# First hand-synchronised version of the whole GNN layer: pre-norm, projection table, looped edge phase with one-hot scatter in PSUM, and node update

A Trainium2 kernel in raw Bass, reviewed for correctness before it was run.

## The reference

~~~python
import numpy as np
import jax
import jax.numpy as jnp
def _softmax(x, axis=-1):
    return jax.nn.softmax(x, axis=axis)
def _gelu(x):
    return jax.nn.gelu(x, approximate=True)
def _silu(x):
    return jax.nn.silu(x)
def _sigmoid(x):
    return jax.nn.sigmoid(x)
def _layernorm(x, axis=-1, eps=1e-05):
    m = jnp.mean(x, axis=axis, keepdims=True)
    v = jnp.var(x, axis=axis, keepdims=True)
    return (x - m) / jnp.sqrt(v + eps)
def _scatter_add(tgt, idx, src, axis=0):
    return tgt.at[idx].add(src)
def _segment_sum(src, seg, n):
    return jax.ops.segment_sum(src, seg, n)
kernel_name = 'mk_gnn_preln_d1_gnn_r32_bc9a25'
def setup_inputs(seed: int=0):
    np.random.seed(seed)
    _w = jnp.asarray
    def _rec_inputs():
        import jax
        import jax.numpy as jnp
        _gk = jax.random.key(seed)
        x = -0.0005121 + 1.001 * jax.random.normal(jax.random.fold_in(_gk, 1), (3125, 64), jnp.float32)
        _s = jax.random.randint(jax.random.fold_in(_gk, 2), (25000,), 0, 3125, jnp.int32)
        _d = jax.random.randint(jax.random.fold_in(_gk, 3), (25000,), 0, 3125, jnp.int32)
        _loop = jnp.arange(3125, dtype=jnp.int32)
        src = jnp.concatenate([_s, _d, _loop])
        dst = jnp.concatenate([_d, _s, _loop])
        _o = jnp.argsort(dst, stable=True)
        src = src[_o]
        dst = dst[_o]
        edge_attr_64 = 0.000189758 + 1.00013 * jax.random.normal(jax.random.fold_in(_gk, 12), (53125, 64), jnp.float32)
        return (x, src, dst, edge_attr_64)
    x, src, dst, edge_attr_64 = _rec_inputs()
    def _L0_gnn_setup():
        import jax, jax.numpy as jnp
        import numpy as np
        N_NODES = 50000
        N_EDGES = 25000
        IN_NODE = 64
        IN_EDGE = 64
        HIDDEN = 128
        OUT_NODE = 64
        def _linear_params(key, fan_in, fan_out):
            k1, k2 = jax.random.split(key)
            bound = 1.0 / np.sqrt(fan_in)
            W = jax.random.uniform(k1, (fan_out, fan_in), jnp.float32, -bound, bound)
            b = jax.random.uniform(k2, (fan_out,), jnp.float32, -bound, bound)
            return (W, b)
        key = jax.random.key(seed)
        ks = jax.random.split(key, 10)
        src_node_features = jax.random.normal(ks[0], (N_NODES, IN_NODE), jnp.float32)
        edge_index = jax.random.randint(ks[1], (2, N_EDGES), 0, N_NODES, dtype=jnp.int32).astype(jnp.int64)
        edge_attr = jax.random.normal(ks[2], (N_EDGES, IN_EDGE), jnp.float32)
        u = jax.random.normal(ks[3], (1, 16), jnp.float32)
        batch = jnp.zeros((N_NODES,), jnp.int64)
        W1a, b1a = _linear_params(ks[4], IN_NODE + IN_EDGE, HIDDEN)
        W1b, b1b = _linear_params(ks[5], HIDDEN, OUT_NODE)
        W2a, b2a = _linear_params(ks[6], IN_NODE + OUT_NODE, HIDDEN)
        W2b, b2b = _linear_params(ks[7], HIDDEN, OUT_NODE)
        Wr, br = _linear_params(ks[8], OUT_NODE + IN_NODE, OUT_NODE)
        return {'src_node_features': src_node_features, 'edge_index': edge_index, 'edge_attr': edge_attr, 'u': u, 'batch': batch, 'W1a': W1a, 'b1a': b1a, 'W1b': W1b, 'b1b': b1b, 'W2a': W2a, 'b2a': b2a, 'W2b': W2b, 'b2b': b2b, 'Wr': Wr, 'br': br}
    _L0_gnn_all = _L0_gnn_setup()
    _L0_gnn_in = {k: v for k, v in _L0_gnn_all.items() if k in ('u', 'W1a', 'b1a', 'W1b', 'b1b', 'W2a', 'b2a', 'W2b', 'b2b', 'Wr', 'br')}
    del _L0_gnn_all
    return {'x': x, 'src': src, 'dst': dst, 'edge_attr_64': edge_attr_64, 'L0_gnn_u': _L0_gnn_in['u'], 'L0_gnn_W1a': _L0_gnn_in['W1a'], 'L0_gnn_b1a': _L0_gnn_in['b1a'], 'L0_gnn_W1b': _L0_gnn_in['W1b'], 'L0_gnn_b1b': _L0_gnn_in['b1b'], 'L0_gnn_W2a': _L0_gnn_in['W2a'], 'L0_gnn_b2a': _L0_gnn_in['b2a'], 'L0_gnn_W2b': _L0_gnn_in['W2b'], 'L0_gnn_b2b': _L0_gnn_in['b2b'], 'L0_gnn_Wr': _L0_gnn_in['Wr'], 'L0_gnn_br': _L0_gnn_in['br']}
def reference(x, src, dst, edge_attr_64, L0_gnn_u, L0_gnn_W1a, L0_gnn_b1a, L0_gnn_W1b, L0_gnn_b1b, L0_gnn_W2a, L0_gnn_b2a, L0_gnn_W2b, L0_gnn_b2b, L0_gnn_Wr, L0_gnn_br):
    import jax
    import jax.numpy as jnp
    def _L0_gnn_ref(src_node_features, edge_index, edge_attr, u, batch, W1a, b1a, W1b, b1b, W2a, b2a, W2b, b2b, Wr, br):
        import jax, jax.numpy as jnp
        import numpy as np
        N_NODES = 50000
        N_EDGES = 25000
        IN_NODE = 64
        IN_EDGE = 64
        HIDDEN = 128
        OUT_NODE = 64
        def _linear_params(key, fan_in, fan_out):
            k1, k2 = jax.random.split(key)
            bound = 1.0 / np.sqrt(fan_in)
            W = jax.random.uniform(k1, (fan_out, fan_in), jnp.float32, -bound, bound)
            b = jax.random.uniform(k2, (fan_out,), jnp.float32, -bound, bound)
            return (W, b)
        n_nodes = src_node_features.shape[0]
        row, col = (edge_index[0], edge_index[1])
        msg = jnp.concatenate([src_node_features[col], edge_attr], axis=1)
        h = jax.nn.relu(msg @ W1a.T + b1a)
        h = h @ W1b.T + b1b
        sums = jax.ops.segment_sum(h, row, num_segments=n_nodes)
        counts = jax.ops.segment_sum(jnp.ones((h.shape[0],), h.dtype), row, num_segments=n_nodes)
        agg = sums / jnp.maximum(counts, 1.0)[:, None]
        z = jnp.concatenate([src_node_features, agg], axis=1)
        z = jax.nn.relu(z @ W2a.T + b2a)
        z = z @ W2b.T + b2b
        out = jnp.concatenate([z, src_node_features], axis=1) @ Wr.T + br
        return out
    edge_index = jnp.stack([src, dst])
    batch0 = jnp.zeros((3125,), jnp.int32)
    h = jnp.maximum(_layernorm(x, axis=-1), 0.0)
    x = x + _L0_gnn_ref(h, edge_index, edge_attr_64, L0_gnn_u, batch0, L0_gnn_W1a, L0_gnn_b1a, L0_gnn_W1b, L0_gnn_b1b, L0_gnn_W2a, L0_gnn_b2a, L0_gnn_W2b, L0_gnn_b2b, L0_gnn_Wr, L0_gnn_br)
    return x
_drawn_inputs = setup_inputs
def setup_inputs(seed=0):
    import zlib
    import numpy as np
    out = dict(_drawn_inputs(seed))
    spreads = {}
    factors = {'edge_attr_64': 8.0,
     'L0_gnn_W1a': 8.0,
     'L0_gnn_b1a': 31.231,
     'L0_gnn_W1b': 8.0,
     'L0_gnn_b1b': 60.644,
     'L0_gnn_b2a': 28.118,
     'L0_gnn_b2b': 11.325,
     'L0_gnn_br': 4.42}
    for name, (base, spread) in spreads.items():
        noise = np.random.default_rng([zlib.crc32(name.encode()), seed]).standard_normal(out[name].shape)
        drawn = base * np.exp(spread * noise) if base else spread * noise
        out[name] = jnp.asarray(drawn.astype(out[name].dtype))
    for name, factor in factors.items():
        out[name] = (out[name] * factor).astype(out[name].dtype)
    return out
~~~

## The kernel

A first version; none has passed the check yet.

The kernel normalises the nodes once, projects them through the node half of W1a and stores that table in DRAM. Each edge then needs only a row gather by `dst` plus a matmul on its own attributes. Messages are summed by `src` through one-hot matmuls that stay resident in four PSUM banks for all 416 edge tiles. An extra message column carries the edge count. Five engine programs with explicit semaphores and per-engine loops over 52 groups overlap loads, gathers and matmuls, and a final pass over 25 node blocks applies the update MLP, the output layer and the residual.

~~~python
import concourse.bass as bass
from concourse import mybir
from contextlib import ExitStack
def gnn_layer(nc, x, src, dst, edge_attr, W1a, b1a, W1b, b1b, W2a, b2a, W2b, b2b, Wr, br, out):
    f32, i32 = mybir.dt.float32, mybir.dt.int32
    ALU, ACT, AX = mybir.AluOpType, mybir.ActivationFunctionType, mybir.AxisListType
    N, D = x.shape
    E = src.shape[0]
    HID = W1a.shape[0]
    NB = 25
    BN = N // NB
    K = 8
    GE = 128 * K
    NG = (E + GE - 1) // GE
    LAST = E - (NG - 1) * GE
    LP, LR = LAST // K, LAST % K
    MW = D + 1
    PER_BANK = 7
    NBANK = (NB + PER_BANK - 1) // PER_BANK
    EPS = 1e-5
    with ExitStack() as ctx:
        def sb(name, shape, dt=f32):
            return ctx.enter_context(nc.sbuf_tensor(name, shape, dt))
        def ps(name, shape, dt=f32):
            return ctx.enter_context(nc.psum_tensor(name, shape, dt))
        def sem(name):
            return ctx.enter_context(nc.semaphore(name))
        ident = sb("ident", [128, 128])
        ones_row = sb("ones_row", [1, 128])
        node_row = sb("node_row", [128, NB * BN])
        rec_mark = sb("rec_mark", [128, 1])
        w1a_in = sb("w1a_in", [HID, 2 * D])
        w1b_in = sb("w1b_in", [D, HID])
        w2a_in = sb("w2a_in", [HID, 2 * D])
        w2b_in = sb("w2b_in", [D, HID])
        wr_in = sb("wr_in", [D, 2 * D])
        w1aT = sb("w1aT", [2 * D, HID])
        weT = sb("weT", [D, HID])
        w1bT = sb("w1bT", [HID, D])
        w2aT = sb("w2aT", [2 * D, HID])
        w2bT = sb("w2bT", [HID, D])
        wrzT = sb("wrzT", [D, D])
        wrhT = sb("wrhT", [D, D])
        b1a_row = sb("b1a_row", [1, HID])
        b1b_row = sb("b1b_row", [1, D])
        br_row = sb("br_row", [1, D])
        b1b_all = sb("b1b_all", [128, D])
        br_all = sb("br_all", [128, D])
        b2a_col = sb("b2a_col", [HID, 1])
        b2b_col = sb("b2b_col", [D, 1])
        xs = sb("xs", [BN, NB, D])
        h_agg = sb("h_agg", [BN, NB, 2 * D])
        xc = sb("xc", [BN, NB, D])
        xsq = sb("xsq", [BN, NB, D])
        stat = sb("stat", [BN, 4, NB])
        hT = sb("hT", [D, NB, BN])
        proj = sb("proj", [BN, 2, HID])
        sums = sb("sums", [BN, NB, MW])
        cnt = sb("cnt", [BN, 3, NB])
        catT = sb("catT", [2 * D, 2, BN])
        z1T = sb("z1T", [HID, BN])
        zT = sb("zT", [D, BN])
        ot = sb("ot", [BN, NB, D])
        proj_dram = nc.dram_tensor("proj_dram", (N, HID), f32, kind="Internal").ap()
        idx_i = sb("idx_i", [NG, 2, GE], i32)
        idx_f = sb("idx_f", [NG, 2, GE])
        srcL = sb("srcL", [128, NG, K])
        dstL = sb("dstL", [128, NG, K], i32)
        srcq = sb("srcq", [128, NG, K])
        mark = sb("mark", [128, NG, K])
        ea = sb("ea", [128, 2, K, D])
        dst_now = sb("dst_now", [128, K], i32)
        pg = sb("pg", [128, K, HID])
        eaT = sb("eaT", [D, 128])
        rT = sb("rT", [HID, 128])
        msg = sb("msg", [128, MW])
        onehot = sb("onehot", [128, NB, BN])
        acc = ps("acc", [128, NBANK, 512])
        pA = ps("pA", [128, 512])
        pB = ps("pB", [128, 512])
        pC = ps("pC", [128, 512])
        pD = ps("pD", [128, 512])
        def acc_of(b):
            c = (b % PER_BANK) * MW
            return acc[0:BN, b // PER_BANK, c:c + MW]
        s_w = sem("weights_loaded")
        s_x = sem("x_loaded")
        s_idx = sem("indices_loaded")
        s_pad = sem("pads_set")
        s_id = sem("identity_made")
        s_iota = sem("node_row_made")
        s_v = sem("vector_step")
        s_a = sem("scalar_step")
        s_tr = sem("pe_transposed")
        s_ev = sem("vector_evacuated")
        s_proj = sem("projection_made")
        s_pe_ev = sem("projection_evacuated")
        s_pst = [sem("projection_stored_0"), sem("projection_stored_1")]
        s_ea = [sem("edges_loaded_0"), sem("edges_loaded_1")]
        s_stage = sem("indices_staged")
        s_g = [sem(f"rows_gathered_{k}") for k in range(K)]
        s_eT = sem("edges_transposed")
        s_eTe = sem("edges_T_evacuated")
        s_h = sem("hidden_made")
        s_r = sem("hidden_relu")
        s_m = sem("message_made")
        s_me = sem("message_evacuated")
        s_used = sem("tile_accumulated")
        s_sum = sem("sums_evacuated")
        s_cat = sem("mean_made")
        s_ct = sem("cat_transposed")
        s_cte = sem("cat_evacuated")
        s_z1 = sem("z1_made")
        s_z1e = sem("z1_relu")
        s_z = sem("z_made")
        s_ze = sem("z_biased")
        s_o = sem("out_made")
        s_oe = sem("out_added")
        s_out = sem("out_stored")
        s_gate = sem("passed")
        NW = 12
        block = ctx.enter_context(nc.Block())
        @block.sync
        def _(sp):
            sp.wait_ge(s_pad, 1)
            for n, a in enumerate((src, dst)):
                sp.dma_start(idx_i[0:NG - 1, n, :], a[0:(NG - 1) * GE].rearrange("(g e) -> g e", e=GE)).then_inc(s_idx, 16)
                sp.dma_start(idx_i[NG - 1:NG, n, 0:LAST], a[(NG - 1) * GE:E].rearrange("(g e) -> g e", g=1)).then_inc(s_idx, 16)
            sp.dma_start(xs[:], x.rearrange("(b p) f -> p b f", p=BN)).then_inc(s_x, 16)
            for t, a in ((w1a_in, W1a), (w1b_in, W1b), (w2a_in, W2a), (w2b_in, W2b), (wr_in, Wr)):
                sp.dma_start(t[:], a).then_inc(s_w, 16)
            for t, a in ((b1a_row, b1a), (b1b_row, b1b), (br_row, br)):
                sp.dma_start(t[:], a.rearrange("(o n) -> o n", o=1)).then_inc(s_w, 16)
            for t, a in ((b1b_all, b1b), (br_all, br)):
                sp.dma_start(t[:], a.rearrange("(o n) -> o n", o=1).to_broadcast((128, D))).then_inc(s_w, 16)
            for t, a in ((b2a_col, b2a), (b2b_col, b2b)):
                sp.dma_start(t[:], a.rearrange("(n o) -> n o", o=1)).then_inc(s_w, 16)
            for b in range(NB):
                sp.wait_ge(s_pe_ev, b + 1)
                sp.dma_start(proj_dram[b * BN:(b + 1) * BN, :], proj[:, b % 2, :]).then_inc(s_pst[b % 2], 16)
            for g in range(2):
                sp.dma_start(ea[:, g, :, :], edge_attr[g * GE:(g + 1) * GE, :].rearrange("(p k) f -> p k f", k=K)).then_inc(s_ea[g], 16)
            def load(g, slot):
                sp.wait_ge(s_used, g * K - K)
                sp.dma_start(ea[:, slot, :, :], edge_attr[bass.ds(g * GE, GE), :].rearrange("(p k) f -> p k f", k=K)).then_inc(s_ea[slot], 16)
            with sp.Fori(1, NG // 2 - 1) as i:
                load(i * 2, 0)
                load(i * 2 + 1, 1)
            load(NG - 2, 0)
            sp.wait_ge(s_used, (NG - 2) * K)
            g0 = (NG - 1) * GE
            sp.dma_start(ea[0:LP, 1, :, :], edge_attr[g0:g0 + LP * K, :].rearrange("(p k) f -> p k f", k=K)).then_inc(s_ea[1], 16)
            sp.dma_start(ea[LP:LP + 1, 1, 0:LR, :], edge_attr[g0 + LP * K:E, :].rearrange("(p k) f -> p k f", k=LR)).then_inc(s_ea[1], 16)
            sp.wait_ge(s_oe, NB)
            sp.dma_start(out.rearrange("(b p) f -> p b f", p=BN), ot[:]).then_inc(s_out, 16)
            sp.wait_ge(s_out, 16)
        @block.gpsimd
        def _(pool):
            nc.gpsimd.memset(idx_i[:, 0, :], NB * BN)
            nc.gpsimd.memset(idx_i[:, 1, :], N - 1).then_inc(s_pad, 1)
            nc.gpsimd.memset(ident[:], 0.0).then_inc(s_id, 1)
            pool.wait_ge(s_id, 1)
            nc.gpsimd.affine_select(out=ident[:], in_=ident[:], compare_op=ALU.not_equal, fill=1.0, base=0,
                                    pattern=[[-1, 128]], channel_multiplier=1).then_inc(s_id, 1)
            nc.gpsimd.iota(node_row[:], pattern=[[1, NB * BN]], base=0, channel_multiplier=0,
                           allow_small_or_imprecise_dtypes=True).then_inc(s_iota, 1)
            nc.gpsimd.iota(rec_mark[:], pattern=[[0, 1]], base=1, channel_multiplier=1,
                           allow_small_or_imprecise_dtypes=True).then_inc(s_iota, 1)
            nc.gpsimd.memset(ones_row[:], 1.0).then_inc(s_iota, 1)
            pool.wait_ge(s_pst[0], 16 * ((NB + 1) // 2))
            pool.wait_ge(s_pst[1], 16 * (NB // 2))
            with pool.Fori(0, NG) as g:
                pool.wait_ge(s_stage, g + 1)
                pool.sem_inc(s_gate, 1)
                for k in range(K):
                    pool.indirect_dma_start(out=pg[:, k, :], out_offset=None, in_=proj_dram,
                                            in_offset=bass.IndirectOffsetOnAxis(ap=dst_now[:, k:k + 1], axis=0)
                                            ).then_inc(s_g[k], 16)
        @block.vector
        def _(dve):
            done = [0]
            def link(ins):
                done[0] += 1
                ins.then_inc(s_v, 1)
                dve.wait_ge(s_v, done[0])
            V = nc.vector
            dve.wait_ge(s_x, 16)
            bc = (BN, NB, D)
            link(V.tensor_reduce(stat[:, 0, :], xs[:], axis=AX.X, op=ALU.add))
            link(V.tensor_scalar(stat[:, 0, :], stat[:, 0, :], 1.0 / D, None, ALU.mult))
            link(V.tensor_tensor(xc[:], xs[:], stat[:, 0, :].unsqueeze(2).to_broadcast(bc), ALU.subtract))
            link(V.tensor_tensor(xsq[:], xc[:], xc[:], ALU.mult))
            link(V.tensor_reduce(stat[:, 1, :], xsq[:], axis=AX.X, op=ALU.add))
            link(V.tensor_scalar(stat[:, 1, :], stat[:, 1, :], 1.0 / D, EPS, ALU.mult, ALU.add))
            dve.wait_ge(s_a, 1)
            link(V.reciprocal(stat[:, 3, :], stat[:, 2, :]))
            link(V.tensor_tensor(xc[:], xc[:], stat[:, 3, :].unsqueeze(2).to_broadcast(bc), ALU.mult))
            link(V.tensor_scalar(h_agg[:, :, 0:D], xc[:], 0.0, None, ALU.max))
            dve.wait_ge(s_idx, 64)
            link(V.tensor_copy(idx_f[:], idx_i[:]))
            for n, (dst_t, src_p) in enumerate(((w1aT, pA[0:2 * D, 0:HID]), (weT, pB[0:D, 0:HID]), (w1bT, pC[0:HID, 0:D]),
                                                (w2aT, pD[0:2 * D, 0:HID]), (w2bT, pA[0:HID, 0:D]), (wrzT, pB[0:D, 0:D]),
                                                (wrhT, pC[0:D, 0:D]))):
                dve.wait_ge(s_tr, n + 1)
                V.tensor_copy(dst_t[:], src_p).then_inc(s_ev, 1)
            n = 7
            for k in range(K):
                for m, dst_t in enumerate((srcL, dstL)):
                    dve.wait_ge(s_tr, n + 1)
                    V.tensor_copy(dst_t[:, :, k], (pA, pB)[m][:, 0:NG]).then_inc(s_ev, 1)
                    n += 1
            for b in range(NB):
                dve.wait_ge(s_tr, n + 1)
                V.tensor_copy(hT[:, b, :], (pC, pD)[b % 2][0:D, 0:BN]).then_inc(s_ev, 1)
                n += 1
            dve.wait_ge(s_ev, n)
            MAGIC = 1.5 * 2 ** 23
            link(V.tensor_scalar(srcq[:], srcL[:], 1.0 / BN, 0.5 / BN - 0.5, ALU.mult, ALU.add))
            link(V.tensor_scalar(srcq[:], srcq[:], MAGIC, -MAGIC, ALU.add, ALU.add))
            link(V.scalar_tensor_tensor(mark[:], srcq[:], -float(BN), srcL[:], ALU.mult, ALU.add))
            link(V.tensor_scalar(mark[:], mark[:], 1.0, None, ALU.add))
            dve.wait_ge(s_iota, 2)
            link(V.reciprocal(rec_mark[:], rec_mark[:]))
            for b in range(NB):
                dve.wait_ge(s_proj, b + 1)
                if b >= 2:
                    dve.wait_ge(s_pst[b % 2], 16 * (b // 2))
                V.tensor_copy(proj[:, b % 2, :], (pA, pB)[b % 2][0:BN, 0:HID]).then_inc(s_pe_ev, 1)
            def group(g, first):
                if not first:
                    for k in range(K):
                        dve.wait_ge(s_g[k], g * 16)
                V.tensor_copy(dst_now[:], dstL[:, bass.ds(g, 1), :].rearrange("p a k -> p (a k)")).then_inc(s_stage, 1)
                for k in range(K):
                    dve.wait_ge(s_eT, g * K + k + 1)
                    V.tensor_copy(eaT[:], pA[0:D, 0:128]).then_inc(s_eTe, 1)
                    if k or not first:
                        dve.wait_ge(s_used, g * K + k)
                    V.tensor_scalar(onehot[:].rearrange("p b n -> p (b n)"), node_row[:],
                                    srcL[:, bass.ds(g, 1), k], None, ALU.is_equal)
                    V.tensor_copy(msg[:, D:MW], mark[:, bass.ds(g, 1), k])
                    dve.wait_ge(s_m, g * K + k + 1)
                    V.tensor_tensor(msg[:, 0:D], pC[:, 0:D], b1b_all[:], ALU.add).then_inc(s_me, 1)
            group(0, True)
            with dve.Fori(1, NG) as g:
                group(g, False)
            dve.wait_ge(s_used, NG * K)
            for b in range(NB):
                ins = V.tensor_copy(sums[:, b, :], acc_of(b))
            link(ins)
            link(V.tensor_scalar(cnt[:, 0, :], sums[:, :, D], rec_mark[0:BN, :], 1.0, ALU.mult, ALU.max))
            link(V.reciprocal(cnt[:, 1, :], cnt[:, 0, :]))
            V.tensor_tensor(h_agg[:, :, D:2 * D], sums[:, :, 0:D], cnt[:, 1, :].unsqueeze(2).to_broadcast(bc),
                            ALU.mult).then_inc(s_cat, 1)
            for b in range(NB):
                dve.wait_ge(s_ct, b + 1)
                V.tensor_copy(catT[:, b % 2, :], (pA, pB)[b % 2][0:2 * D, 0:BN]).then_inc(s_cte, 1)
                dve.wait_ge(s_z, b + 1)
                V.tensor_scalar(zT[:], pD[0:D, 0:BN], b2b_col[:], None, ALU.add).then_inc(s_ze, 1)
                dve.wait_ge(s_o, b + 1)
                link(V.tensor_tensor(ot[:, b, :], pC[0:BN, 0:D], xs[:, b, :], ALU.add))
                V.tensor_tensor(ot[:, b, :], ot[:, b, :], br_all[0:BN, :], ALU.add).then_inc(s_oe, 1)
        @block.scalar
        def _(act):
            A = nc.scalar
            act.wait_ge(s_v, 6)
            A.activation(stat[:, 2, :], stat[:, 1, :], ACT.Sqrt).then_inc(s_a, 1)
            with act.Fori(0, NG) as g:
                for k in range(K):
                    act.wait_ge(s_h, g * K + k + 1)
                    A.activation(rT[:], pB[:, 0:128], ACT.Relu).then_inc(s_r, 1)
            for b in range(NB):
                act.wait_ge(s_z1, b + 1)
                A.activation(z1T[:], pA[0:HID, 256:256 + BN], ACT.Relu, bias=b2a_col[:]).then_inc(s_z1e, 1)
        @block.tensor
        def _(pe):
            T = nc.tensor
            pe.wait_ge(s_w, 16 * NW)
            pe.wait_ge(s_id, 2)
            jobs = [(pA[0:2 * D, 0:HID], w1a_in[:]), (pB[0:D, 0:HID], w1a_in[:, D:2 * D]), (pC[0:HID, 0:D], w1b_in[:]),
                    (pD[0:2 * D, 0:HID], w2a_in[:]), (pA[0:HID, 0:D], w2b_in[:]), (pB[0:D, 0:D], wr_in[:, 0:D]),
                    (pC[0:D, 0:D], wr_in[:, D:2 * D])]
            for n, (o, a) in enumerate(jobs):
                if n >= 4:
                    pe.wait_ge(s_ev, n - 3)
                T.transpose(o, a, ident[0:a.shape[0], 0:a.shape[0]]).then_inc(s_tr, 1)
            n = 7
            pe.wait_ge(s_v, 10)
            pe.wait_ge(s_ev, 7)
            for k in range(K):
                for m in range(2):
                    if k:
                        pe.wait_ge(s_ev, n - 1)
                    T.transpose((pA, pB)[m][:, 0:NG], idx_f[:, m, :].rearrange("g (p k) -> g k p", k=K)[:, k, :],
                                ident[0:NG, 0:NG]).then_inc(s_tr, 1)
                    n += 1
            for b in range(NB):
                if b >= 2:
                    pe.wait_ge(s_ev, n - 1)
                T.transpose((pC, pD)[b % 2][0:D, 0:BN], h_agg[:, b, 0:D], ident[0:BN, 0:BN]).then_inc(s_tr, 1)
                n += 1
            pe.wait_ge(s_ev, n)
            pe.wait_ge(s_iota, 3)
            for b in range(NB):
                if b >= 2:
                    pe.wait_ge(s_pe_ev, b - 1)
                o = (pA, pB)[b % 2][0:BN, 0:HID]
                T.matmul(o, hT[:, b, :], w1aT[0:D, :], start=True, stop=False)
                T.matmul(o, ones_row[:, 0:BN], b1a_row[:], start=False, stop=True).then_inc(s_proj, 1)
            pe.wait_ge(s_pe_ev, NB)
            def group(g, slot, first):
                pe.wait_ge(s_ea[slot], ea_count(g, slot))
                pe.sem_inc(s_gate, 1)
                for k in range(K):
                    t = g * K + k
                    T.transpose(pA[0:D, 0:128], ea[:, slot, k, :], ident[:]).then_inc(s_eT, 1)
                    pe.wait_ge(s_g[k], g * 16 + 16)
                    T.matmul(pB[:, 0:128], pg[:, k, :], ident[:], start=True, stop=False)
                    pe.wait_ge(s_eTe, t + 1)
                    T.matmul(pB[:, 0:128], weT[:], eaT[:], start=False, stop=True).then_inc(s_h, 1)
                    pe.wait_ge(s_r, t + 1)
                    T.matmul(pC[:, 0:D], rT[:], w1bT[:], start=True, stop=True).then_inc(s_m, 1)
                    pe.wait_ge(s_me, t + 1)
                    for b in range(NB):
                        last = T.matmul(acc_of(b), onehot[:, b, :], msg[:], start=(first and k == 0 and b % PER_BANK == 0),
                                        stop=False, skip_group_check=True)
                    last.then_inc(s_used, 1)
            def ea_count(g, slot):
                return g * 8 + (16 if slot == 0 else 8)
            group(0, 0, True)
            group(1, 1, False)
            with pe.Fori(1, NG // 2 - 1) as i:
                group(i * 2, 0, False)
                group(i * 2 + 1, 1, False)
            group(NG - 2, 0, False)
            pe.wait_ge(s_ea[1], (NG // 2 + 1) * 16)
            group(NG - 1, 1, False)
            pe.wait_ge(s_cat, 1)
            for b in range(NB):
                if b >= 2:
                    pe.wait_ge(s_oe, b - 1)
                T.transpose((pA, pB)[b % 2][0:2 * D, 0:BN], h_agg[:, b, :], ident[0:BN, 0:BN]).then_inc(s_ct, 1)
                pe.wait_ge(s_cte, b + 1)
                T.matmul(pA[0:HID, 256:256 + BN], w2aT[:], catT[:, b % 2, :], start=True, stop=True).then_inc(s_z1, 1)
                pe.wait_ge(s_z1e, b + 1)
                T.matmul(pD[0:D, 0:BN], w2bT[:], z1T[:], start=True, stop=True).then_inc(s_z, 1)
                pe.wait_ge(s_ze, b + 1)
                T.matmul(pC[0:BN, 0:D], zT[:], wrzT[:], start=True, stop=False)
                T.matmul(pC[0:BN, 0:D], hT[:, b, :], wrhT[:], start=False, stop=True).then_inc(s_o, 1)
_INS = ['x', 'src', 'dst', 'edge_attr_64'] + ['L0_gnn_' + w for w in ('W1a', 'b1a', 'W1b', 'b1b', 'W2a', 'b2a', 'W2b', 'b2b', 'Wr', 'br')]
def kernel(**inputs):
    import numpy as np
    import concourse.bacc as bacc
    from concourse.bass_utils import run_bass_kernel_spmd
    nc = bacc.Bacc("TRN2", target_bir_lowering=False, num_devices=1)
    arrays, args = {}, []
    for name in _INS:
        a = np.ascontiguousarray(inputs[name])
        arrays[f"in_{name}"] = a
        args.append(nc.dram_tensor(f"in_{name}", a.shape, mybir.dt.from_np(a.dtype), kind="ExternalInput").ap())
    args.append(nc.dram_tensor("out_0", inputs['x'].shape, mybir.dt.float32, kind="ExternalOutput").ap())
    gnn_layer(nc, *args)
    r = run_bass_kernel_spmd(nc, [arrays], core_ids=[0])
    return r.results[0]["out_0"]
~~~

## The check

The check is the build for the chip, then a run in the instruction-level simulator with its race detector on. The run must end, and the outputs must be finite and agree with the reference within bounds. The ways it can end:

A. it passes
B. a data race: two accesses to the same memory (SBUF, PSUM or DRAM) that nothing orders, a PSUM bank conflict among them
C. a semaphore race: a wait that different increments can meet, or an increment or clear that is not ordered with a wait and can change what the wait sees
D. deadlock or hang: instructions wait on each other for ever, whether the build finds the cycle, the simulator stops, or the run times out
E. NaN or inf turns up in an output or on the way
F. wrong values: finite, but they differ from the reference by more than the check allows
G. a read of memory that was never written or still holds another tile's data, or an access out of bounds
H. the build refuses the kernel: no space, an operand or instruction that the hardware rules do not allow, or a check of the builder such as low-precision accumulation
I. the chip stops the program with an error

## The review, before the run

The sizes are N=3125, E=53125, NB=25, BN=125, GE=1024 and NG=52. The last group holds 901 edges, so LP=112 and LR=5.

**PSUM accumulators.** `acc` takes four banks and `pA`..`pD` one each, eight in all. Seven blocks of 65 columns use 455 of 512. `start` is set only for b=0, 7, 14, 21 of the first tile. The Trainium skill's PSUM page says such a matmul clears the bits of the whole bank on each quadrant it writes. 125 partitions round up to all four quadrants, so the other blocks overwrite and later tiles add. DVE reads `acc` only after `dve.wait_ge(s_used, NG * K)`.

**Edge buffers.** `load` waits for `s_used >= (g-1)*8`, which means groups through g-2 are finished, and g-2 owned that slot. `ea_count` gives 16(j+1) for group 2j and for group 2j+1. The last group adds two DMAs to 400, and PE waits for 27*16 = 432. The loop covers groups 2..49; 50 and 51 follow it. Lanes beyond the last edge keep finite data from group 49, and their `src` of 3125 matches no one-hot column.

**Gather.** `dst_now` is rewritten after every `s_g[k] >= g*16`. `pg` has no wait of its own. `s_stage` for group g follows DVE's wait on `s_m` for the last tile of g-1, and that matmul comes after PE's read of `pg`, so the chain holds. The `proj_dram` stores are waited for in full, 13*16 and 12*16.

**Tile chain.**
- `pA`/`eaT`: `s_eT`, `s_eTe`.
- `pB`/`rT`: `s_h`, `s_r`.
- `pC`/`msg`: `s_m`, `s_me`.
- `onehot` and the mark column: rewritten after `s_used >= t`.

No cycle appears: DVE stages indices before it waits for any tile of that group. Several places attach the increment only to the last of several instructions on one engine (one-hot, mark and message; 25 matmuls; two pad memsets). These need only in-order completion.

**Setup.** There are 12 weight DMAs and NW=12. The tenth `link` is the index cast, matching `pe.wait_ge(s_v, 10)`. Jobs number 7+16+25 = 48, and `s_ev >= n-1` frees the bank used two jobs earlier. The bias tiles that DVE and ACT read reach them through PE's `s_w` wait and then `s_tr` or `s_z1`.

**Final pass.** `pA` holds both the transpose and z1. PE writes z1 after `s_cte` and writes `pA` again after `s_z1e`. `pC` is rewritten after `s_ze` of the next block, which follows the linked read. `catT` alternates slots; `zT` and `z1T` are rewritten only after PE's next increment.

**Layout and values.** Index element p*8+k of group g matches `"(p k) f -> p k f"`. Gathering by `dst` and summing by `src` matches `row, col`. Rounding for the mark sees q±0.496, far from a tie, provided each ALU step is fp32, as the VectorE page states. The count column is c(p+1) times a rounded 1/(p+1), so its error is negligible. The weight transposes and the residual agree with the reference.

**Initialisation and space.** `idx_i` is padded before its loads, and SP waits on `s_pad`. Tensors total roughly 125 KB per partition. DVE instructions have at most one PSUM tensor input.

**Least trusted.** The scalar operand `srcL[:, bass.ds(g, 1), k]` puts a runtime address in a per-partition scalar. The indirect gather's offsets were instead staged in `dst_now`, so a builder refusal is conceivable. `s_gate` is incremented by PE and Pool without mutual order, but nothing waits on it. The wait for 416 inside the last group follows the 432 wait, so it cannot be met ambiguously. Register pressure in the unrolled PE loop is a smaller build risk.

Chances: A 68%, B 6%, C 4%, D 4%, E 2%, F 5%, G 2%, H 8%, I 1%.

Forecast: A

## The result

The version passed the check.

## Why

The run shows that the build, the race detector and the comparison with the reference all accepted this version. It does not show which line mattered. What follows rests on reading the code, and every "slip" is not run.

**Resident sums in PSUM.** `start=(first and k == 0 and b % PER_BANK == 0)` sets the flag for only four matmuls, one per bank of `acc`. A start clears the written-bits of the whole bank, so the bank's other blocks (six, or three in the last bank) find clear bits and overwrite, and later tiles add. Had every block started in the first tile, each start would have cleared the bits of the blocks before it. Their second tile would then have replaced the first tile's sums: finite, wrong values.

**Edge slots.** `load` holds its refills with `sp.wait_ge(s_used, g * K - K)`, so groups 0 to g-2 are done, and g-2 was the slot's last owner. One group less, `(g - 2) * K`, would have let the DMA write rows that PE could still be transposing.

The last group needs two DMAs. Odd groups 1 to 49 give 25 × 16 = 400 on `s_ea[1]`, and the two DMAs bring it to 432. PE waits for `(NG // 2 + 1) * 16` = 432 first. With only the 416 inside `group`, increments from both DMAs could have met the wait before either had landed in full.

**Gather.** Two buffers must be free before the next group's gather.
- `dst_now` is rewritten only after `dve.wait_ge(s_g[k], g * 16)` for all eight `k`.
- `pg` is covered indirectly. DVE's copy that raises `s_stage` follows its `s_m` wait for the previous group's last tile, and that matmul follows PE's last read of `pg`. Staging a group's indices earlier, say beside the previous group's first tile, would have broken this.

**Projection table.** `dve.wait_ge(s_pst[b % 2], 16 * (b // 2))` keeps a `proj` half until its earlier store has landed. Pool waits for 13 × 16 and 12 × 16 before the first gather, so the whole table is in DRAM.

**One-hot and message.** DVE rewrites both after `dve.wait_ge(s_used, g * K + k)`, which counts all earlier tiles. `s_me` sits on the last of the three DVE writes and relies on in-order completion.

**Counts.** The offset in `0.5 / BN - 0.5` keeps the value to be rounded within 0.496 of the wanted integer. Without the `0.5 / BN`, node 125 would give exactly 0.5. That rounds to even, to 0, and makes its mark 126 instead of 1.

**Padding.** Missing lanes carry `src` 3125, which equals no value in `node_row` (0 to 3124), and `dst` 3124, a valid row. Their attributes are finite rows left from group 49. SP's `s_pad` wait puts the memsets before the index loads.

**Final pass.** z1 shares bank `pA` with the even blocks' transposes. `s_cte` ends DVE's read before z1 is written, and `s_z1e` ends ScalarE's read before the next write.

The evidence does not settle the margin to the error bound, nor behaviour under other engine timings beyond what the waits enforce.

## On a chip

The Trainium skill's ScalarE page gives sqrt a loose generation budget and a measured worst case of 58 ULP on [1,2). The simulator pass leaves open how the runtime-addressed scalar operand `srcL[:, bass.ds(g, 1), k]` behaves on the chip; nothing shown bears on that.

## The review in hindsight

The forecast was right. Two of the steps it rests on are the count of `s_ea[1]` to 432 across the two tail DMAs, and the indirect release of `pg`: "`s_stage` for group g follows DVE's wait on `s_m` for the last tile of g-1". The first is closed by an explicit wait for the full sum. The second has no direct wait beside the reuse and is closed by a chain of waits and engine program order.

There are two small gaps. The review says that the `proj_dram` stores are waited for in full, but never checks the reuse of the two `proj` halves; `dve.wait_ge(s_pst[b % 2], 16 * (b // 2))` closes that. It also passes over the Sqrt activation in its numerics.

The main doubt, a refusal of the runtime-offset scalar operand, falls under the 8% given to H, with its reason stated. The pass shows that this builder accepts it.

## What to carry to other kernels

When several accumulation groups are open at once in the same PSUM bank and quadrants, let only the first matmul issued there carry the start flag, keep the groups in disjoint columns, and check that every other first matmul writes into cleared bits. For a buffer with no wait of its own, follow the chain from the last read to the next write through the semaphore waits and each engine's program order. When one slot is filled by more than one DMA in flight on one semaphore, require the full sum of their increments before the first read. Where rounding stands in for floor, work out the distance to the nearest tie.
